# A change to a kernel

A Trainium2 kernel in raw Bass. Each change is traced through the code before it is run; then its result is given, and at the end why.

## The inputs

From the reference program:

~~~python
kernel_name = 'mk_sandwich_d1_jaxref_r4_d12b7d'
~~~

The reference program's inputs, by name, type and shape:

~~~text
L0_attn_query: float32 [8, 1024, 256]
L0_attn_mask: int32 [2, 512]
L0_attn_q_w: float32 [256, 256]
L0_attn_q_b: float32 [256]
L0_attn_k_w: float32 [256, 256]
L0_attn_k_b: float32 [256]
L0_attn_v_w: float32 [256, 256]
L0_attn_v_b: float32 [256]
L0_attn_out_w: float32 [256, 256]
L0_attn_out_b: float32 [256]
L0_ffn_gate_w: float32 [16, 256]
L0_ffn_w_gate: float32 [16, 256, 128]
L0_ffn_w_up: float32 [16, 256, 128]
L0_ffn_w_down: float32 [16, 128, 256]
L0_ffn_sw_gate: float32 [256, 128]
L0_ffn_sw_up: float32 [256, 128]
L0_ffn_sw_down: float32 [128, 256]
~~~

## The kernel

This version passes the check below. Parts that the changes do not touch are left out, as marked.

~~~python
import concourse.bass as bass
from concourse import mybir
from contextlib import ExitStack
BATCHES, SEQ, D = 8, 1024, 256
HEADS = 16
DH = D // HEADS
CH = 128
CHUNKS = SEQ // CH
HALF = SEQ // 2
HC = HALF // CH
KD = D // 128
QUADS = HEADS // 4
STEPS = 2 * QUADS
# ... lines 14 to 19 left out
TOKENS = BATCHES * SEQ
GROUP = 512
GROUPS = TOKENS // GROUP
EPS = 1e-5
RSQRT_SEED = 0x5F3759DF
F32 = mybir.dt.float32
F32R = mybir.dt.float32r
I32 = mybir.dt.int32
ALU = mybir.AluOpType
ACT = mybir.ActivationFunctionType
# ... lines 30 to 53 stand in the diff
def attention_stage(nc, x, x1, wq, wk, wv, wo, biases, ob, ident_dram):
    xv = x.rearrange("(n p) d -> p n d", p=CH)
    x1v = x1.rearrange("(n p) d -> p n d", p=CH)
    ctx = ExitStack()
    with ctx:
        def sb(name, shape, dt=F32):
            return ctx.enter_context(nc.sbuf_tensor(name, shape, dt))
        def pb(name, shape):
            return ctx.enter_context(nc.psum_tensor(name, shape, F32))
        def sem(name):
            return ctx.enter_context(nc.semaphore(name))
        ident = sb("ident", [128, 128])
        w_parts = {n: [sb(f"w{n}_hi", [128, KD, D], F32R), sb(f"w{n}_lo", [128, KD, D], F32R)] for n in "qkvo"}
        bias_raw = sb("bias_raw", [128, 3, KD])
        bias = sb("bias", [128, 3, KD])
        out_bias = sb("out_bias", [128, 2, D])
        x_in = sb("x_in", [128, CHUNKS, D])
        xT = [sb("xT_hi", [128, KD, SEQ], F32R), sb("xT_lo", [128, KD, SEQ], F32R)]
# ... lines 72 to 77 left out
        v_quad = [sb(f"v_quad{q}", [128, CHUNKS, 4 * VW + 16]) for q in range(QUADS)]
        probs = [sb(f"probs{i}", [128, 4, HALF]) for i in range(2)]
        row_max = [sb(f"row_max{f}", [128, 4 * HC]) for f in range(2)]
        shift_row = [sb(f"shift_row{f}", [4 * HC, CH], F32R) for f in range(2)]
        o_sb = sb("o_sb", [128, HALF])
# ... lines 83 to 101 stand in the diff
        o_bank = pb("o_bank", [128, HALF])
        job_bank = pb("job_bank", [128, 512])
        first_bank = [job_bank, o_bank]
        passed = {e: sem(f"passed_{e}") for e in ("dve", "pool", "sp")}
        const_loaded = sem("const_loaded")
        ones_set = sem("ones_set")
        stacks_set = sem("stacks_set")
        bias_set = sem("bias_set")
        weights_split = sem("weights_split")
# ... lines 111 to 118 stand in the diff
        pool_chain = sem("pool_chain")
        x1_stored = sem("x1_stored")
        stack_loaded = [sem(f"stack_loaded{q}") for q in range(QUADS)]
        v_copied = sem("v_copied")
        st_ready = sem("st_ready")
        exp_done = sem("exp_done")
        pv_done = sem("pv_done")
        smax_ready = sem("smax_ready")
        smax_read = sem("smax_read")
        recip_ready = sem("recip_ready")
        shift_loaded = sem("shift_loaded")
        o_stored = sem("o_stored")
# ... lines 131 to 136 stand in the diff
        block = ctx.enter_context(nc.Block())
        @block.sync
        def _(sp):
            sp.dma_start(x_in[:, :, :], xv[:, 0:CHUNKS, :]).then_inc(x_loaded, 16)
# ... lines 141 to 149 left out
            def load_stack(B, q, first):
                m = q // 2
                sp.wait_ge(job_read["QK"], nth("QK", B, 4 * m + 3))
                if not first:
                    sp.wait_ge(st_ready, 4 * (UNITS * (B - 1) + 16 * (q + 1)))
                for j in range(4):
                    h, p, base = 4 * q + j, j // 2, 64 * (j % 2)
                    src = slice(DH * (h % 8), DH * (h % 8) + DH)
                    for rows, pair in ((0, slice(0, 4, 2)), (16, slice(1, 3)), (48, slice(0, 4, 3))):
                        sp.dma_start(qk_stack[q][base + rows:base + rows + DH, p, :, :].bitcast(F32),
                                     qk_parts[src, m, pair, :].bitcast(F32)).then_inc(stack_loaded[q], 16)
                for base in (0, 64):
                    sp.dma_start(qk_stack[q][base + 32:base + 33, :, 0, :].bitcast(F32),
                                 qk_stack[q][base + 33:base + 34, :, 0, :].bitcast(F32)).then_inc(stack_loaded[q], 16)
# ... lines 164 to 170 left out
            def load_residual(B, f):
                wait_apart(sp, x1_stored, 16 * (2 * B + f + 1), passed["sp"])
                sp.dma_start(x_res[:, :, :], xv[:, bass.ds(B * CHUNKS + f * HC, HC), :]).then_inc(res_loaded, 16)
            def store_x1(B, f):
                wait_apart(sp, x1_ready, 2 * B + f + 2, passed["sp"])
                sp.dma_start(x1v[:, bass.ds(B * CHUNKS + f * HC, HC), :], x_res[:, :, :]).then_inc(x1_stored, 16)
# ... lines 177 to 182 left out
            def batch(b, first, last, next_last):
                if not first:
                    load_residual(b - 1, 0)
# ... lines 186 to 195 stand in the diff
                if not last:
# ... lines 197 to 212 stand in the diff
            store_x1(BATCHES - 1, 0)
            load_residual(BATCHES - 1, 1)
            store_x1(BATCHES - 1, 1)
            sp.wait_ge(x1_stored, 16 * (2 * BATCHES + 1))
        @block.tensor
        def _(pe):
            mm = nc.tensor.matmul
            before = []
# ... lines 221 to 242 left out
            def pv(U, S, s, kc):
                q = s // 2
                if kc == 0 and not (isinstance(S, int) and S == 0):
                    pe.wait_ge(o_stored, S)
                pe.wait_ge(exp_done, 4 * U + 4)
                for j in range(4):
# ... lines 249 to 259 stand in the diff
                    for c in range(HC):
                        last = nc.tensor.transpose(job_bank[:, c * CH:(c + 1) * CH],
# ... lines 262 to 276 stand in the diff
                elif kind == "SH":
                    pe.wait_ge(smax_read, 2 * CHUNKS * nth("SH", B, i))
                    last = nc.tensor.transpose(job_bank[0:4 * HC, 0:CH], row_max[i % 2][:, :], ident[:, :])
                elif kind == "OT":
                    pe.wait_ge(o_stored, nth("OT", B, i))
                    for c in range(HC):
                        last = nc.tensor.transpose(job_bank[:, c * CH:(c + 1) * CH], o_sb[:, c * CH:(c + 1) * CH], ident[:, :])
                elif kind == "CT":
                    f, k = i // 2, i % 2
                    pe.wait_ge(job_read["OT"], nth("OT", B, 6 + f))
                    for c in range(HC):
                        last = nc.tensor.transpose(job_bank[:, c * CH:(c + 1) * CH],
# ... lines 289 to 301 stand in the diff
                    pe.wait_ge(weights_split, 9)
                job(kind, 0, i, job_bank=first_bank[n % 2], banks=2)
            pe.wait_ge(job_read["QK"], nth("QK", 0, 7))
            before.clear()
# ... lines 306 to 316 left out
            def batch(b, first, last):
                for u in range(UNITS):
                    s, kc = u // CHUNKS, u % CHUNKS
# ... lines 320 to 341 left out
                    pv(U, S, s, kc)
                    scores(2)
# ... lines 344 to 352 stand in the diff
            for i in range(2):
                job("CT", BATCHES - 1, i)
            for i in range(2):
                job("OP", BATCHES - 1, i)
# ... lines 357 to 361 left out
        def _(act):
            def job(kind, B, i, job_bank=job_bank):
                act.wait_ge(job_ready[kind], nth(kind, B, i))
                if kind == "XT":
                    half, k = i // 2, i % 2
                    if not (isinstance(B, int) and B == 0):
                        act.wait_ge(job_ready["V"], nth("V", B - 1, 3))
                    nc.scalar.activation(xT[0][:, k, half * HALF:(half + 1) * HALF], job_bank[:, :],
                                         ACT.Identity).then_inc(job_hi["XT"], 1)
                elif kind == "QK":
                    m, half, n = i // 4, i // 2 % 2, i % 2
                    if i == 0 and not (isinstance(B, int) and B == 0):
                        act.wait_ge(stack_loaded[3], STACK_INC * B)
                    nc.scalar.activation(compact["qk"[n]][0][:, m, half * HALF:(half + 1) * HALF], job_bank[:, :],
                                         ACT.Identity, bias=bias[:, n, m:m + 1]).then_inc(job_hi["QK"], 1)
                elif kind == "V":
                    if i == 0 and not (isinstance(B, int) and B == 0):
                        act.wait_ge(v_copied, QUADS * B)
                    nc.scalar.activation(v_stage[:, 2 * i:2 * i + 2, :, 0:DH],
                                         job_bank[:, :].rearrange("p (c h d) -> p c h d", c=2, h=HEADS),
                                         ACT.Copy).then_inc(job_read["V"], 1)
                elif kind == "CT":
# ... lines 384 to 389 stand in the diff
            for n, (kind, i) in enumerate(FIRST_JOBS):
                job(kind, 0, i, first_bank[n % 2])
            for i in range(4):
                job("V", 0, i, first_bank[(i + 1) % 2])
            def store_o(S):
                act.wait_ge(pv_done, CHUNKS * S)
                if not (isinstance(S, int) and S == 1):
                    act.wait_ge(job_ready["OT"], S - 1)
                nc.scalar.activation(o_sb[:, :], o_bank[:, :], ACT.Copy).then_inc(o_stored, 1)
            def batch(b, first, last):
                for u in range(UNITS):
                    s, kc = u // CHUNKS, u % CHUNKS
                    U, S = UNITS * b + u, STEPS * b + s
                    for i in range(4):
                        act.wait_ge(st_ready, 4 * U + i + 1)
                        if i == 0 and U >= 2:
                            act.wait_ge(pv_done, U - 1)
                        nc.scalar.activation(probs[kc % 2][:, ORDER[i], :], st_bank[i % RING][:, :],
# ... lines 408 to 470 stand in the diff
                at = HC * (2 * p + e) + c
                v.reduce_max(row_max[s % 2][:, at:at + 1], sm_bank[e][:, :], AX_X).then_inc(smax_read, 1)
            def job(kind, B, i, job_bank=job_bank):
                if kind in ("XT", "QK", "CT"):
                    dve.wait_ge(job_hi[kind], nth(kind, B, i))
                    if kind == "XT":
                        half, k = i // 2, i % 2
                        at = (slice(None), k, slice(half * HALF, (half + 1) * HALF))
                        v.tensor_tensor(xT[1][at], job_bank[:, :], xT[0][at].bitcast(F32),
                                        ALU.subtract).then_inc(job_read[kind], 1)
                    else:
                        if kind == "QK":
                            m, half, n = i // 4, i // 2 % 2, i % 2
                            at = (slice(None), m, slice(half * HALF, (half + 1) * HALF))
                            hi, lo, col = compact["qk"[n]][0][at], compact["qk"[n]][1][at], bias[:, n, m:m + 1]
                        else:
                            k = i % 2
                            hi, lo, col = cT[0][:, k, :], cT[1][:, k, :], bias[:, 2, k:k + 1]
# ... lines 489 to 495 stand in the diff
                    f = i % 2
                    S = STEPS * B + i
                    if not (isinstance(S, int) and S < 2):
                        dve.wait_ge(shift_loaded, 64 * (S - 1))
                    v.tensor_scalar(shift_row[f][:, :], job_bank[0:4 * HC, 0:CH], -1.0, None,
                                    ALU.mult).then_inc(job_read["SH"], 1)
                elif kind == "OT":
                    q, f = i // 2, i % 2
                    S = STEPS * B + i
                    o4 = job_bank[:, :].rearrange("p (c j w) -> p c j w", c=HC, j=4)
                    v.reciprocal(recip[:, :, :, :], o4[:, :, :, DH:DH + 1]).then_inc(recip_ready, 1)
                    if q == 0 and not (isinstance(B, int) and B == 0):
                        dve.wait_ge(job_ready["CT"], nth("CT", B - 1, 2 * f + 1))
                    dve.wait_ge(recip_ready, S + 1)
# ... lines 510 to 528 stand in the diff
            v.tensor_copy(bias[:, 1:3, :], bias_raw[:, 1:3, :]).then_inc(bias_set, 1)
            dve.wait_ge(bias_set, 2)
            dve.wait_ge(weights_split, 1)
            raw = {"q": scaled[:, :, :], "k": w_raw["k"], "v": w_raw["v"], "o": w_raw["o"]}
            for n in "qkvo":
                v.tensor_copy(w_parts[n][0][:, :, :], raw[n]).then_inc(weights_split, 1)
# ... lines 535 to 540 left out
            for S in range(2):
                for kc in range(CHUNKS):
                    reduce(S, S, kc, 1)
                    reduce(S, S, kc, 0)
                if S == 0:
                    job("SH", 0, 0)
            def batch(b, first, last):
                for u in range(UNITS):
# ... lines 549 to 588 stand in the diff
            def set_stacks(q):
                g.memset(v_quad[q][:, :, :], 1.0).then_inc(stacks_set, 1)
# ... lines 591 to 601 stand in the diff
                    wait_apart(pool, pv_done, UNITS * (B - 1) + 16 * (q + 1), passed["pool"])
                g.tensor_copy(v_quad[q][:, :, 0:4 * VW].rearrange("p c (h w) -> p c h w", h=4),
# ... lines 604 to 616 stand in the diff
            for q in range(1, QUADS):
                set_stacks(q)
            wait_apart(pool, stacks_set, 5 * QUADS, passed["pool"])
            for q in range(3):
# ... lines 621 to 639 stand in the diff
    GC = GROUP // CH
    WC = 3 * D
    ctx = ExitStack()
    with ctx:
        def sb(name, shape, dt=F32):
            return ctx.enter_context(nc.sbuf_tensor(name, shape, dt))
        def pb(name, shape):
            return ctx.enter_context(nc.psum_tensor(name, shape, F32))
        def sem(name):
            return ctx.enter_context(nc.semaphore(name))
# ... lines 650 to 657 left out
        x_in = sb("f_x_in", [128, GC, D])
        x_res = sb("f_x_res", [128, GC, D])
        x_sq = sb("x_sq", [128, D])
        xT = [[sb(f"f_xT_hi{i}", [128, KD, GROUP], F32R), sb(f"f_xT_lo{i}", [128, KD, GROUP], F32R)] for i in range(2)]
        stats = sb("f_stats", [128, GC, 6])
        mv = sb("f_mv", [128, GC, 2])
        var, rstd, newton = sb("f_var", [128, GC]), sb("f_rstd", [128, GC]), sb("f_newton", [128, GC])
# ... lines 665 to 685 left out
        job_bank = pb("f_job_bank", [128, 512])
# ... lines 687 to 691 left out
        S = {n: sem(n) for n in names}
        w_loaded = [sem(f"w_loaded{i}") for i in range(2)]
        cb_loaded = [sem(f"cb_loaded{i}") for i in range(4)]
        passed = {e: sem(f"f_passed_{e}") for e in ("dve", "pool", "sp")}
# ... lines 696 to 698 left out
        ROUTE = 1 + 2 * GC + 4
        @block.sync
        def _(sp):
# ... lines 702 to 742 left out
            def group(g, first, last):
                for e in range(EXPERTS):
                    load_cb(g, e)
                    if first and e + INTERLEAVE < ALL_E:
                        load_w(e + INTERLEAVE)
                    if e == 1 and not first:
                        load_res(g - 1)
                    if e == 9 and not last:
                        wait_apart(sp, S["xT_ready"], KD * (g + 2), passed["sp"])
                        if isinstance(g, int):
                            if g + 2 < GROUPS:
                                load_x(g + 2)
                        else:
                            load_x(g + 2)
                    if e == 12 and not first:
# ... lines 758 to 770 stand in the diff
        @block.tensor
        def _(pe):
            mm = nc.tensor.matmul
            before = []
            READ = {"XT": "xT_read", "LG": "lg_read", "CB": "cbT_read", "GT": "gT_read"}
            NTH = {"XT": KD, "LG": 1, "CB": 1, "GT": KD}
            def take_bank(kind, g, i):
                if before:
                    k0, g0, i0 = before.pop()
# ... lines 780 to 843 left out
            def group(g, par, first, last):
                if not first:
                    before.clear()
                    before.append(("CB", g, 0))
                for e in range(ALL_E):
                    if e + 2 < ALL_E:
                        gu(g, par, e + 2, first)
                    elif not last:
                        gu(g + 1, 1 - par, e + 2 - ALL_E, False)
                    if not last and e in (4, 6):
                        xt(g + 1, 1 - par, (e - 4) // 2)
                    if not last and e == 8:
                        lg(g + 1, 1 - par)
# ... lines 857 to 869 stand in the diff
            def split_hi(e):
                act.wait_ge(w_loaded[e % 2], 48 * (e // 2 + 1))
                a_(w[0][:, e, :], w_raw[e % 2][:, :], ACT.Copy).then_inc(S["w_hi_ready"], 1)
            def xt_hi(g, par, k):
                act.wait_ge(S["xT_ready"], KD * g + k + 1)
                if not (isinstance(g, int) and g < 2):
                    act.wait_ge(S["gu_ready"], ALL_E * (g - 1))
                a_(xT[par][0][:, k, :], job_bank[:, :], ACT.Identity).then_inc(S["xT_hi_ready"], 1)
# ... lines 878 to 924 left out
            def group(g, par, first, last):
                for e in range(ALL_E):
                    silu(g, par, e)
                    if e > 0:
                        h_hi(g, par, e - 1)
                    elif not first:
                        h_hi(g - 1, 1 - par, ALL_E - 1)
                    if e == 1 and not first:
                        store_y(g - 1)
                    if first and e + INTERLEAVE < ALL_E:
                        split_hi(e + INTERLEAVE)
                    if not last:
                        if e in (5, 6):
                            squares(g + 1, 2 * (e - 5))
                            squares(g + 1, 2 * (e - 5) + 1)
                        if e in (7, 9):
# ... lines 941 to 953 stand in the diff
        def _(dve):
            v = nc.vector
# ... lines 956 to 959 left out
            def rsqrt_step(n, dst, var_, source, guard, tmp, chain, base):
                if not (isinstance(base, int) and base + n == 0):
                    dve.wait_ge(chain, base + n)
                if n == 0:
                    ins = v.tensor_scalar(var_, source, guard[0], None, guard[1])
                elif n == 1:
                    ins = v.tensor_scalar(dst.bitcast(I32), var_.bitcast(I32), 1, None, ALU.logical_shift_right)
                elif n == 2:
                    ins = v.tensor_scalar(dst.bitcast(I32), dst.bitcast(I32), -1, RSQRT_SEED, ALU.mult, ALU.add)
                elif n % 3 == 0:
                    ins = v.scalar_tensor_tensor(tmp, dst, -0.5, dst, ALU.mult, ALU.mult)
                elif n % 3 == 1:
                    ins = v.tensor_tensor(tmp, tmp, var_, ALU.mult)
                else:
                    ins = v.scalar_tensor_tensor(dst, tmp, 1.5, dst, ALU.add, ALU.mult)
                ins.then_inc(chain, 1)
# ... lines 976 to 1093 left out
            def group(g, par, first, last):
                for e in range(ALL_E):
# ... lines 1096 to 1120 left out
                    if not first:
                        if e == 4:
                            y_stats(g - 1)
# ... lines 1124 to 1136 stand in the diff
                y_rstd(GROUPS - 1, n)
        @block.gpsimd
        def _(pool):
            gp = nc.gpsimd
            def norm_x(g):
                wait_apart(pool, S["ln_chain"], LN * (g + 1), passed["pool"])
# ... lines 1143 to 1145 left out
            def finish(g):
                wait_apart(pool, S["y_chain"], LN * (g + 1), passed["pool"])
                for c in range(GC):
                    gp.tensor_scalar(y[:, c, :], y[:, c, :], mv_y[:, c, 0:1], rstd_y[:, c:c + 1],
                                     ALU.subtract, ALU.mult).then_inc(S["y_normed"], 1)
                wait_apart(pool, S["f_res_loaded"], 16 * (g + 1), passed["pool"])
                wait_apart(pool, S["y_normed"], GC * (g + 1), passed["pool"])
                gp.tensor_tensor(x_res[:, :, :], y[:, :, :], x_res[:, :, :], ALU.add).then_inc(S["out_ready"], 1)
            pool.sem_inc(S["out_ready"], 1)
            norm_x(0)
            def group(g, first, last):
                if not last:
# ... lines 1158 to 1167 stand in the diff
    import concourse.bacc as bacc
    from concourse.bass_utils import run_bass_kernel_spmd
# ... lines 1170 to 1190 left out
~~~

## The check

Each version is built for the chip and then run in the instruction-level simulator with its race detector on. The run must end, and the outputs must be finite and agree with the reference within bounds. A version can fail by a data race, a semaphore race, a deadlock, NaN or inf, wrong values, a read of memory that it has not written, or a refusal by the build. The simulator fills memory that was never written with NaN and refuses most reads of bytes that still belong to an earlier tile. The race detector takes semaphore waits and drains, with what follows from them, as order. Queue order serves between TensorE's matmuls and transposes, except in the row-tile case below; on another engine it does not order a compute instruction's write after an earlier compute instruction's read, whatever the distance. It also counts as data races, when nothing orders them, two engines on one PSUM bank and 32-partition quadrant, reads included; two matmuls from different row tiles of one tiling mode into one bank and quadrant; and two Pool instructions in which different Q7 cores both read or both write the same 16 partitions, the cores being counted from each operand's start partition. A wait on an engine's compute instruction covers its earlier compute instructions. Most reads of SBUF or PSUM bytes last written under another tensor's name are refused, padding included.

## Change 1, to the kernel above

~~~diff
--- before.py
+++ after.py
@@ -30,24 +30,28 @@
 AX_X = mybir.AxisListType.X
 PARTS = [(0, 0), (1, 0), (0, 1)]
 JOBS = {
-    0: ("CT", -1, 0), 2: ("OT", -1, 7), 3: ("CT", -1, 1), 5: ("OP", -1, 0), 7: ("OP", -1, 1),
-    11: ("CT", -1, 2), 12: ("CT", -1, 3), 45: ("OP", -1, 2), 46: ("OP", -1, 3),
-    23: ("XT", 1, 0), 24: ("XT", 1, 1), 27: ("XT", 1, 2), 28: ("XT", 1, 3),
-    29: ("QK", 1, 0), 30: ("QK", 1, 1), 31: ("QK", 1, 2), 32: ("QK", 1, 3),
-    35: ("QK", 1, 4), 36: ("QK", 1, 5), 37: ("QK", 1, 6), 38: ("QK", 1, 7),
-    39: ("V", 1, 0), 40: ("V", 1, 1), 43: ("V", 1, 2), 44: ("V", 1, 3),
+    0: ("CT", -1, 0, None), 3: ("CT", -1, 1, None), 12: ("CT", -1, 2, None), 13: ("CT", -1, 3, None),
+    2: ("OT", -1, 7, None),
+    23: ("XT", 1, 0, None), 24: ("XT", 1, 1, None), 27: ("XT", 1, 2, None), 28: ("XT", 1, 3, None),
 }
 for _s in range(STEPS):
-    JOBS[8 * _s + 1] = ("SH", 0, _s + 1)
+    JOBS[8 * _s + 1] = ("SH", 0, _s + 1, None)
     if _s:
-        JOBS[8 * _s + 2] = ("OT", 0, _s - 1)
-X_STATS = {2: 0, 5: 1, 7: 2, 9: 3, 10: 4, 14: 5, 15: 6, 16: 7}
-A_STATS = {29: 0, 30: 1, 47: 2, 48: 3}
-RSTD = {17: ("x", 0), 18: ("x", 3), 19: ("x", 6), 20: ("x", 9),
-        31: ("a0", 0), 32: ("a0", 3), 36: ("a0", 6), 37: ("a0", 9),
-        51: ("a1", 0), 52: ("a1", 3), 53: ("a1", 6), 54: ("a1", 9)}
+        JOBS[8 * _s + 2] = ("OT", 0, _s - 1, None)
+for _kind, _off, _i, _at in (
+        ("OP", -1, 0, (6, 7, 8, 11)), ("OP", -1, 2, (16, 19, 20, 21)),
+        ("QK", 1, 0, (29, 30, 31, 32, 35, 36, 37, 38)), ("V", 1, 0, (39, 40, 43, 44, 45, 46, 47, 48)),
+        ("QK", 1, 4, (51, 52, 53, 54, 55, 56, 59, 60))):
+    for _n, _u in enumerate(_at):
+        JOBS[_u] = (_kind, _off, _i + _n // 2, _n % 2)
+X_STATS = {0: 0, 2: 1, 5: 2, 6: 3, 7: 4, 8: 5, 9: 6, 12: 7}
+A_STATS = {10: (0, 0), 14: (0, 1), 17: (0, 2), 18: (0, 3), 22: (1, 0), 23: (1, 1), 26: (1, 2), 30: (1, 3)}
+SEEDS = {15: "x", 21: "a0", 32: "a1"}
 FIRST_JOBS = [("XT", i) for i in range(4)] + [("QK", i) for i in range(8)]
 PER_BATCH = {"XT": 4, "QK": 8, "V": 4, "SH": 8, "OT": 8, "CT": 4, "OP": 4}
+def skipped(job, first, last):
+    kind, off, i, part = job
+    return off == -1 and first or off == 1 and last or last and kind == "SH" and i == STEPS
 def wait_apart(engine, semaphore, value, passed):
     engine.wait_ge(semaphore, value)
     engine.sem_inc(passed, 1)
@@ -83,19 +87,19 @@
         recip = sb("recip", [128, HC, 4, 1])
         ctx_tok = [sb(f"ctx_tok{f}", [128, HC, D]) for f in range(2)]
         cT = [sb("cT_hi", [128, KD, HALF], F32R), sb("cT_lo", [128, KD, HALF], F32R)]
-        attn_out = sb("attn_out", [128, HC, D])
+        attn_out = [sb(f"attn_out{f}", [128, HC, D]) for f in range(2)]
         x_res = sb("x_res", [128, HC, D])
         stats = sb("stats", [128, CHUNKS, 6])
-        stats_a = sb("stats_a", [128, HC, 6])
-        scaled = sb("scaled", [128, KD, D])
+        stats_a = [sb(f"stats_a{f}", [128, HC, 6]) for f in range(2)]
+        scaled = x_res[:, 0:KD, :]
         mv_x = sb("mv_x", [128, CHUNKS, 2])
-        mv_a = sb("mv_a", [128, HC, 2])
+        mv_a = [sb(f"mv_a{f}", [128, HC, 2]) for f in range(2)]
         rstd_x = sb("rstd_x", [128, CHUNKS])
-        rstd_a = sb("rstd_a", [128, HC])
+        rstd_a = [sb(f"rstd_a{f}", [128, HC]) for f in range(2)]
         newton = sb("newton", [128, CHUNKS])
-        newton_a = sb("newton_a", [128, HC])
+        newton_a = [sb(f"newton_a{f}", [128, HC]) for f in range(2)]
         var_x = sb("var_x", [128, CHUNKS])
-        var_a = sb("var_a", [128, HC])
+        var_a = [sb(f"var_a{f}", [128, HC]) for f in range(2)]
         w_raw = {n: probs[0][:, i, :].rearrange("p (k d) -> p k d", k=KD) for i, n in enumerate("qkvo")}
         st_bank = [pb(f"st_bank{i}", [128, HALF]) for i in range(RING)]
         sm_bank = [pb(f"sm_bank{e}", [128, SEQ]) for e in range(2)]
@@ -111,8 +115,11 @@
         x_loaded = sem("x_loaded")
         x_normed = sem("x_normed")
         mean_x_ready = sem("mean_x_ready")
-        ln_x_chain = sem("ln_x_chain")
-        ln_a_chain = sem("ln_a_chain")
+        stats_x_done = sem("stats_x_done")
+        stats_a_done = sem("stats_a_done")
+        seed_chain = sem("seed_chain")
+        rstd_chain = sem("rstd_chain")
+        op_biased = sem("op_biased")
         mean_a_ready = sem("mean_a_ready")
         res_loaded = sem("res_loaded")
         x1_ready = sem("x1_ready")
@@ -131,6 +138,8 @@
         job_ready = {k: sem(f"{k}_ready") for k in PER_BATCH}
         job_read = {k: sem(f"{k}_read") for k in PER_BATCH}
         job_hi = {k: sem(f"{k}_hi") for k in ("XT", "QK", "CT")}
+        def seed_no(chain, B):
+            return 3 * B - 2 if chain == "x" and B else 0 if chain == "x" else 3 * B + 2 if chain == "a0" else 3 * B + 3
         def nth(kind, B, i):
             return B * PER_BATCH[kind] + (i + 1)
         STACK_INC = 16 * (4 * 3 + 2)
@@ -186,10 +195,15 @@
                 load_shift(b, 1)
                 if first:
                     sp.wait_ge(stacks_set, 5 * QUADS)
+                else:
+                    load_stack(b, 2, False)
                 load_stack(b, 3, first)
                 load_shift(b, 2)
                 load_shift(b, 3)
                 load_shift(b, 4)
+                if not first:
+                    store_x1(b - 1, 0)
+                    load_residual(b - 1, 1)
                 if not (last or next_last):
                     load_x(b + 2)
                 load_shift(b, 5)
@@ -197,16 +211,12 @@
                     load_stack(b + 1, 0, False)
                 load_shift(b, 6)
                 if not first:
-                    store_x1(b - 1, 0)
-                    load_residual(b - 1, 1)
+                    store_x1(b - 1, 1)
                 if not last:
                     load_stack(b + 1, 1, False)
                 load_shift(b, 7)
                 if not last:
-                    load_stack(b + 1, 2, False)
                     load_shift(b, 8)
-                if not first:
-                    store_x1(b - 1, 1)
             for b in range(BATCHES):
                 batch(b, b == 0, b == BATCHES - 1, b == BATCHES - 2)
             load_residual(BATCHES - 1, 0)
@@ -249,11 +259,13 @@
                     last = mm(o_bank[32 * j:32 * j + 32, :], v_quad[q][:, kc, VW * j:VW * j + 32],
                               probs[0 if kc % 2 == 0 else 1][:, j, :], start=(kc == 0), stop=(kc == CHUNKS - 1))
                 last.then_inc(pv_done, 1)
-            def job(kind, B, i, job_bank=job_bank, banks=1):
-                if len(before) == banks:
-                    k0, B0, i0 = before.pop(0)
-                    pe.wait_ge(job_read[k0], nth(k0, B0, i0))
-                before.append((kind, B, i))
+            def job(kind, B, i, part=None, job_bank=job_bank, banks=1):
+                if part != 1:
+                    if len(before) == banks:
+                        k0, B0, i0 = before.pop(0)
+                        pe.wait_ge(job_read[k0], nth(k0, B0, i0))
+                    before.append((kind, B, i))
+                parts = (0, 1) if part is None else (part,)
                 if kind == "XT":
                     half, k = i // 2, i % 2
                     pe.wait_ge(x_normed, B * CHUNKS + HC * (half + 1))
@@ -262,15 +274,18 @@
                                                    x_in[:, half * HC + c, k * 128:(k + 1) * 128], ident[:, :])
                 elif kind == "QK":
                     m, half, n = i // 4, i // 2 % 2, "qk"[i % 2]
-                    pe.wait_ge(job_read["XT"], nth("XT", B, 2 * half + 1))
+                    if part != 1:
+                        pe.wait_ge(job_read["XT"], nth("XT", B, 2 * half + 1))
+                    for k in parts:
+                        for t, (a, w) in enumerate(PARTS):
+                            last = mm(job_bank[:, :], w_parts[n][w][:, k, m * 128:(m + 1) * 128],
+                                      xT[a][:, k, half * HALF:(half + 1) * HALF],
+                                      start=(k == 0 and t == 0), stop=(k == KD - 1 and t == len(PARTS) - 1))
+                elif kind == "V":
+                    if part != 1:
+                        pe.wait_ge(job_read["XT"], nth("XT", B, 3))
                     steps = [(k, a, w) for k in range(KD) for a, w in PARTS]
-                    for t, (k, a, w) in enumerate(steps):
-                        last = mm(job_bank[:, :], w_parts[n][w][:, k, m * 128:(m + 1) * 128],
-                                  xT[a][:, k, half * HALF:(half + 1) * HALF], start=(t == 0), stop=(t == len(steps) - 1))
-                elif kind == "V":
-                    pe.wait_ge(job_read["XT"], nth("XT", B, 3))
-                    steps = [(k, a, w) for k in range(KD) for a, w in PARTS]
-                    for c in (2 * i, 2 * i + 1):
+                    for c in [2 * i + n for n in parts]:
                         for t, (k, a, w) in enumerate(steps):
                             last = mm(job_bank[:, (c % 2) * D:(c % 2 + 1) * D], xT[a][:, k, c * CH:(c + 1) * CH],
                                       w_parts["v"][w][:, k, :], start=(t == 0), stop=(t == len(steps) - 1))
@@ -289,13 +304,15 @@
                                                    ctx_tok[f][:, c, k * 128:(k + 1) * 128], ident[:, :])
                 else:
                     f, h = i // 2, i % 2
-                    pe.wait_ge(job_read["CT"], nth("CT", B, 2 * f + 1))
+                    if part != 1:
+                        pe.wait_ge(job_read["CT"], nth("CT", B, 2 * f + 1))
                     steps = [(k, a, w) for k in range(KD) for a, w in PARTS]
-                    for c in (2 * h, 2 * h + 1):
+                    for c in [2 * h + n for n in parts]:
                         for t, (k, a, w) in enumerate(steps):
                             last = mm(job_bank[:, (c % 2) * D:(c % 2 + 1) * D], cT[a][:, k, c * CH:(c + 1) * CH],
                                       w_parts["o"][w][:, k, :], start=(t == 0), stop=(t == len(steps) - 1))
-                last.then_inc(job_ready[kind], 1)
+                if part != 0:
+                    last.then_inc(job_ready[kind], 1)
             pe.wait_ge(const_loaded, 16 * 8)
             for n, (kind, i) in enumerate(FIRST_JOBS):
                 if (kind, i) == ("QK", 0):
@@ -344,9 +361,9 @@
                     maximum(0, 0)
                     maximum(0, 1)
                     scores(3)
-                    kind, off, i = JOBS.get(u, ("", 0, 0))
-                    if kind and not (off == -1 and first or off == 1 and last or last and kind == "SH" and i == STEPS):
-                        job(kind, b + off, i)
+                    if u in JOBS and not skipped(JOBS[u], first, last):
+                        kind, off, i, part = JOBS[u]
+                        job(kind, b + off, i, part)
             for b in range(BATCHES):
                 batch(b, b == 0, b == BATCHES - 1)
             job("OT", BATCHES - 1, 7)
@@ -384,6 +401,13 @@
                     k = i % 2
                     nc.scalar.activation(cT[0][:, k, :], job_bank[:, :], ACT.Identity,
                                          bias=bias[:, 2, k:k + 1]).then_inc(job_hi["CT"], 1)
+                elif kind == "OP":
+                    f, h = i // 2, i % 2
+                    if h == 0 and B > 0:
+                        act.wait_ge(x1_ready, 2 * B + f)
+                    nc.scalar.activation(attn_out[f][:, 2 * h:2 * h + 2, :],
+                                         job_bank[:, :].rearrange("p (c d) -> p c d", c=2),
+                                         ACT.Copy).then_inc(job_read["OP"], 1)
             act.wait_ge(weights_split, 9)
             act.wait_ge(bias_set, 2)
             act.wait_ge(ones_set, 1)
@@ -408,63 +432,51 @@
                                              ACT.Exp).then_inc(exp_done, 1)
                     if kc == 0 and not (first and s == 0):
                         store_o(S)
-                    if u - 1 in JOBS:
-                        kind, off, i = JOBS[u - 1]
-                        if kind in ("XT", "QK", "V", "CT") and not (off == -1 and first or off == 1 and last):
+                    if u - 1 in JOBS and not skipped(JOBS[u - 1], first, last):
+                        kind, off, i, part = JOBS[u - 1]
+                        if kind in ("XT", "QK", "V", "CT", "OP") and part != 0:
                             job(kind, b + off, i)
             for b in range(BATCHES):
                 batch(b, b == 0, b == BATCHES - 1)
             store_o(STEPS * BATCHES)
-            for i in range(4):
-                job("CT", BATCHES - 1, i)
+            for f in range(2):
+                for kind in ("CT", "OP"):
+                    for i in (2 * f, 2 * f + 1):
+                        job(kind, BATCHES - 1, i)
         @block.vector
         def _(dve):
             v = nc.vector
-            LN_X = CHUNKS + 12
-            LN_A = HC + 12
-            def rsqrt_step(n, dst, var, mv, tmp, chain, base):
-                if not (isinstance(base, int) and base + n == 0):
-                    dve.wait_ge(chain, base + n)
-                if n == 0:
-                    ins = v.tensor_scalar(var, mv, EPS, None, ALU.add)
-                elif n == 1:
-                    ins = v.tensor_scalar(dst.bitcast(I32), var.bitcast(I32), 1, None, ALU.logical_shift_right)
-                elif n == 2:
-                    ins = v.tensor_scalar(dst.bitcast(I32), dst.bitcast(I32), -1, RSQRT_SEED, ALU.mult, ALU.add)
-                elif n % 3 == 0:
-                    ins = v.scalar_tensor_tensor(tmp, dst, -0.5, dst, ALU.mult, ALU.mult)
-                elif n % 3 == 1:
-                    ins = v.tensor_tensor(tmp, tmp, var, ALU.mult)
-                else:
-                    ins = v.scalar_tensor_tensor(dst, tmp, 1.5, dst, ALU.add, ALU.mult)
-                ins.then_inc(chain, 1)
             def ln_x_stats(B, c):
                 if c == 0:
                     dve.wait_ge(x_loaded, 16 * (B + 1))
-                if not (isinstance(B, int) and B == 0):
-                    dve.wait_ge(x_normed, CHUNKS * B)
-                v.bn_stats(stats[:, c, :], x_in[:, c, :]).then_inc(ln_x_chain, 1)
+                    if B > 0:
+                        dve.wait_ge(x_normed, CHUNKS * B)
+                v.bn_stats(stats[:, c, :], x_in[:, c, :]).then_inc(stats_x_done, 1)
             def ln_x_aggr(B, c):
-                wait_apart(dve, ln_x_chain, LN_X * B + c + 1, passed["dve"])
+                wait_apart(dve, stats_x_done, CHUNKS * B + c + 1, passed["dve"])
                 v.bn_aggr(mv_x[:, c, :], stats[:, c, :]).then_inc(mean_x_ready, 1)
-            def ln_x_rstd(B, n):
-                if n == 0:
-                    dve.wait_ge(mean_x_ready, CHUNKS * (B + 1))
-                rsqrt_step(n, rstd_x[:, :], var_x[:, :], mv_x[:, :, 1], newton[:, :], ln_x_chain, LN_X * B + CHUNKS)
-            def ln_a_stats(B, i):
-                f, h = i // 2, i % 2
-                H = 2 * B + f
-                dve.wait_ge(job_read["OP"], nth("OP", B, i))
-                for c in (2 * h, 2 * h + 1):
-                    v.bn_stats(stats_a[:, c, :], attn_out[:, c, :]).then_inc(ln_a_chain, 1)
-                for c in (2 * h, 2 * h + 1):
-                    wait_apart(dve, ln_a_chain, LN_A * H + c + 1, passed["dve"])
-                    v.bn_aggr(mv_a[:, c, :], stats_a[:, c, :]).then_inc(mean_a_ready, 1)
-            def ln_a_rstd(B, f, n):
-                H = 2 * B + f
-                if n == 0:
-                    dve.wait_ge(mean_a_ready, HC * (H + 1))
-                rsqrt_step(n, rstd_a[:, :], var_a[:, :], mv_a[:, :, 1], newton_a[:, :], ln_a_chain, LN_A * H + HC)
+            def ln_a_stats(B, f, c):
+                wait_apart(dve, op_biased, PER_BATCH["OP"] * B + 2 * f + c // 2 + 1, passed["dve"])
+                if B > 0 and c == 0:
+                    dve.wait_ge(x1_ready, 2 * B + f)
+                v.bn_stats(stats_a[f][:, c, :], attn_out[f][:, c, :]).then_inc(stats_a_done, 1)
+            def ln_a_aggr(B, f, c):
+                wait_apart(dve, stats_a_done, HC * (2 * B + f) + c + 1, passed["dve"])
+                v.bn_aggr(mv_a[f][:, c, :], stats_a[f][:, c, :]).then_inc(mean_a_ready, 1)
+            def seed(n, var, mv, dst):
+                v.tensor_scalar(var, mv, EPS, None, ALU.add).then_inc(seed_chain, 1)
+                dve.wait_ge(seed_chain, 3 * n + 1)
+                v.tensor_scalar(dst.bitcast(I32), var.bitcast(I32), 1, None,
+                                ALU.logical_shift_right).then_inc(seed_chain, 1)
+                dve.wait_ge(seed_chain, 3 * n + 2)
+                v.tensor_scalar(dst.bitcast(I32), dst.bitcast(I32), -1, RSQRT_SEED, ALU.mult,
+                                ALU.add).then_inc(seed_chain, 1)
+            def seed_x(B):
+                dve.wait_ge(mean_x_ready, CHUNKS * (B + 1))
+                seed(seed_no("x", B), var_x[:, :], mv_x[:, :, 1], rstd_x[:, :])
+            def seed_a(B, f):
+                dve.wait_ge(mean_a_ready, HC * (2 * B + f + 1))
+                seed(seed_no(f"a{f}", B), var_a[f][:, :], mv_a[f][:, :, 1], rstd_a[f][:, :])
             def reduce(S, s, kc, e):
                 p, c = kc // HC, kc % HC
                 dve.wait_ge(smax_ready, 2 * (CHUNKS * S + kc) + (1 - e) + 1)
@@ -489,7 +501,7 @@
                         v.scalar_tensor_tensor(lo, job_bank[:, :], col, hi.bitcast(F32), ALU.add,
                                                ALU.subtract).then_inc(job_read[kind], 1)
                     return
-                if kind == "V":
+                if kind in ("V", "OP"):
                     return
                 dve.wait_ge(job_ready[kind], nth(kind, B, i))
                 if kind == "SH":
@@ -510,19 +522,12 @@
                     v.tensor_tensor(ctx_tok[f][:, :, 64 * q:64 * q + 64].rearrange("p c (j w) -> p c j w", j=4),
                                     o4[:, :, :, 0:DH], recip[:, :, :, :].to_broadcast([128, HC, 4, DH]),
                                     ALU.mult).then_inc(job_read["OT"], 1)
-                else:
-                    f, h = i // 2, i % 2
-                    if h == 0:
-                        dve.wait_ge(x1_ready, 2 * B + f + 1)
-                    v.tensor_tensor(attn_out[:, 2 * h:2 * h + 2, :], job_bank[:, :].rearrange("p (c d) -> p c d", c=2),
-                                    out_bias[:, :, :], ALU.add).then_inc(job_read["OP"], 1)
             v.memset(v_stage[:, :, :, :], 1.0).then_inc(ones_set, 1)
             for c in range(CHUNKS):
                 ln_x_stats(0, c)
             for c in range(CHUNKS):
                 ln_x_aggr(0, c)
-            for n in range(12):
-                ln_x_rstd(0, n)
+            seed_x(0)
             dve.wait_ge(const_loaded, 16 * 8)
             v.tensor_scalar(scaled[:, :, :], w_raw["q"], DH ** -0.5, None, ALU.mult).then_inc(weights_split, 1)
             v.tensor_scalar(bias[:, 0, :], bias_raw[:, 0, :], DH ** -0.5, None, ALU.mult).then_inc(bias_set, 1)
@@ -549,40 +554,39 @@
                     s, kc = u // CHUNKS, u % CHUNKS
                     S = STEPS * b + s
                     maxima = s + 2 < STEPS or not last
-                    if u - 1 in JOBS:
-                        kind, off, i = JOBS[u - 1]
-                        if not (off == -1 and first or off == 1 and last or last and kind == "SH" and i == STEPS):
+                    if u - 1 in JOBS and not skipped(JOBS[u - 1], first, last):
+                        kind, off, i, part = JOBS[u - 1]
+                        if part != 0:
                             job(kind, b + off, i)
                     if maxima:
                         reduce(S + 2, (s + 2) % STEPS, kc, 1)
                     if not last and u in X_STATS:
                         ln_x_stats(b + 1, X_STATS[u])
                     if not first and u in A_STATS:
-                        ln_a_stats(b - 1, A_STATS[u])
-                    if u in RSTD:
-                        chain, n0 = RSTD[u]
-                        for n in range(n0, n0 + 3):
-                            if n == n0 + 2 and maxima:
-                                reduce(S + 2, (s + 2) % STEPS, kc, 0)
-                            if chain == "x" and not last:
-                                ln_x_rstd(b + 1, n)
-                            elif chain != "x" and not first:
-                                ln_a_rstd(b - 1, int(chain[1]), n)
-                    elif maxima:
+                        ln_a_stats(b - 1, *A_STATS[u])
+                    if u in SEEDS:
+                        if SEEDS[u] == "x":
+                            if not last:
+                                seed_x(b + 1)
+                        elif not first:
+                            seed_a(b - 1, int(SEEDS[u][1]))
+                    if maxima:
                         reduce(S + 2, (s + 2) % STEPS, kc, 0)
                     if not last and u in X_STATS:
                         ln_x_aggr(b + 1, X_STATS[u])
+                    if not first and u in A_STATS:
+                        ln_a_aggr(b - 1, *A_STATS[u])
             for b in range(BATCHES):
                 batch(b, b == 0, b == BATCHES - 1)
             job("OT", BATCHES - 1, 7)
             for f in range(2):
                 job("CT", BATCHES - 1, 2 * f)
                 job("CT", BATCHES - 1, 2 * f + 1)
-                for i in (2 * f, 2 * f + 1):
-                    job("OP", BATCHES - 1, i)
-                    ln_a_stats(BATCHES - 1, i)
-                for n in range(12):
-                    ln_a_rstd(BATCHES - 1, f, n)
+                for c in range(HC):
+                    ln_a_stats(BATCHES - 1, f, c)
+                for c in range(HC):
+                    ln_a_aggr(BATCHES - 1, f, c)
+                seed_a(BATCHES - 1, f)
         @block.gpsimd
         def _(pool):
             g = nc.gpsimd
@@ -591,11 +595,29 @@
                 for p in range(2):
                     g.memset(q_stack[q][p][:, :].bitcast(F32), 0.0).then_inc(stacks_set, 1)
                     g.memset(k_stack[q][p][:, :].bitcast(F32), 1.0).then_inc(stacks_set, 1)
+            def rsqrt(n, dst, var, tmp):
+                wait_apart(pool, seed_chain, 3 * (n + 1), passed["pool"])
+                for i in range(3):
+                    if i:
+                        pool.wait_ge(rstd_chain, 12 * n + 4 * i)
+                    g.tensor_tensor(tmp, dst, dst, ALU.mult).then_inc(rstd_chain, 1)
+                    pool.wait_ge(rstd_chain, 12 * n + 4 * i + 1)
+                    g.tensor_tensor(tmp, tmp, var, ALU.mult).then_inc(rstd_chain, 1)
+                    pool.wait_ge(rstd_chain, 12 * n + 4 * i + 2)
+                    g.tensor_scalar(tmp, tmp, -0.5, 1.5, ALU.mult, ALU.add).then_inc(rstd_chain, 1)
+                    pool.wait_ge(rstd_chain, 12 * n + 4 * i + 3)
+                    g.tensor_tensor(dst, dst, tmp, ALU.mult).then_inc(rstd_chain, 1)
+                wait_apart(pool, rstd_chain, 12 * (n + 1), passed["pool"])
             def norm_x(B):
-                wait_apart(pool, ln_x_chain, (CHUNKS + 12) * (B + 1), passed["pool"])
+                rsqrt(seed_no("x", B), rstd_x[:, :], var_x[:, :], newton[:, :])
                 for c in range(CHUNKS):
                     g.tensor_scalar(x_in[:, c, :], x_in[:, c, :], mv_x[:, c, 0:1], rstd_x[:, c:c + 1],
                                     ALU.subtract, ALU.mult).then_inc(x_normed, 1)
+            def add_bias(B, f):
+                for h in range(2):
+                    wait_apart(pool, job_read["OP"], nth("OP", B, 2 * f + h), passed["pool"])
+                    at = attn_out[f][:, 2 * h:2 * h + 2, :]
+                    g.tensor_tensor(at, at, out_bias[:, :, :], ALU.add).then_inc(op_biased, 1)
             def copy_v(B, q, first):
                 wait_apart(pool, job_read["V"], nth("V", B, 3), passed["pool"])
                 if not first:
@@ -604,13 +626,13 @@
                               v_stage[:, :, 4 * q:4 * q + 4, :]).then_inc(v_copied, 1)
             def residual(B, f):
                 H = 2 * B + f
-                wait_apart(pool, ln_a_chain, (HC + 12) * (H + 1), passed["pool"])
+                rsqrt(seed_no(f"a{f}", B), rstd_a[f][:, :], var_a[f][:, :], newton_a[f][:, :])
                 for c in range(HC):
-                    g.tensor_scalar(attn_out[:, c, :], attn_out[:, c, :], mv_a[:, c, 0:1], rstd_a[:, c:c + 1],
+                    g.tensor_scalar(attn_out[f][:, c, :], attn_out[f][:, c, :], mv_a[f][:, c, 0:1], rstd_a[f][:, c:c + 1],
                                     ALU.subtract, ALU.mult).then_inc(pool_chain, 1)
                 wait_apart(pool, res_loaded, 16 * (H + 1), passed["pool"])
                 wait_apart(pool, pool_chain, HC * (H + 1), passed["pool"])
-                g.tensor_tensor(x_res[:, :, :], attn_out[:, :, :], x_res[:, :, :], ALU.add).then_inc(x1_ready, 1)
+                g.tensor_tensor(x_res[:, :, :], attn_out[f][:, :, :], x_res[:, :, :], ALU.add).then_inc(x1_ready, 1)
             pool.sem_inc(x1_ready, 1)
             set_stacks(0)
             norm_x(0)
@@ -621,19 +643,22 @@
                 copy_v(0, q, True)
             def batch(b, first, last):
                 copy_v(b, 3, first)
+                if not first:
+                    add_bias(b - 1, 0)
                 if not last:
                     norm_x(b + 1)
                 if not first:
                     residual(b - 1, 0)
+                    add_bias(b - 1, 1)
+                    residual(b - 1, 1)
                 if not last:
                     for q in range(3):
                         copy_v(b + 1, q, False)
-                if not first:
-                    residual(b - 1, 1)
             for b in range(BATCHES):
                 batch(b, b == 0, b == BATCHES - 1)
-            residual(BATCHES - 1, 0)
-            residual(BATCHES - 1, 1)
+            for f in range(2):
+                add_bias(BATCHES - 1, f)
+                residual(BATCHES - 1, f)
 def expert_stage(nc, x1, out, comb_dram, gate_w, w_gate, w_up, w_down, sw_gate, sw_up, sw_down, ident_dram):
     x1v = x1.rearrange("(n p) d -> p n d", p=CH)
     outv = out.rearrange("(n p) d -> p n d", p=CH)
@@ -758,13 +783,8 @@
                         store_out(g - 1)
                 if not last:
                     store_comb(g + 1)
-            group(0, True, False)
-            with sp.Fori(1, GROUPS - 3, 2) as g:
-                group(g, False, False)
-                group(g + 1, False, False)
-            group(GROUPS - 3, False, False)
-            group(GROUPS - 2, False, False)
-            group(GROUPS - 1, False, True)
+            for g in range(GROUPS):
+                group(g, g == 0, g == GROUPS - 1)
             load_res(GROUPS - 1)
             store_out(GROUPS - 1)
             sp.wait_ge(S["out_stored"], 16 * (GROUPS + 1))
@@ -857,13 +877,8 @@
                     down(g, par, e)
                     if not last and e == 13:
                         cbt(g + 1)
-            group(0, 0, True, False)
-            with pe.Fori(1, GROUPS - 3, 2) as g:
-                group(g, 1, False, False)
-                group(g + 1, 0, False, False)
-            group(GROUPS - 3, 1, False, False)
-            group(GROUPS - 2, 0, False, False)
-            group(GROUPS - 1, 1, False, True)
+            for g in range(GROUPS):
+                group(g, g % 2, g == 0, g == GROUPS - 1)
         @block.scalar
         def _(act):
             a_ = nc.scalar.activation
@@ -941,13 +956,8 @@
                             xt_hi(g + 1, 1 - par, (e - 7) // 2)
                         if e == 12:
                             tanh(g + 1)
-            group(0, 0, True, False)
-            with act.Fori(1, GROUPS - 3, 2) as g:
-                group(g, 1, False, False)
-                group(g + 1, 0, False, False)
-            group(GROUPS - 3, 1, False, False)
-            group(GROUPS - 2, 0, False, False)
-            group(GROUPS - 1, 1, False, True)
+            for g in range(GROUPS):
+                group(g, g % 2, g == 0, g == GROUPS - 1)
             h_hi(GROUPS - 1, 1, ALL_E - 1)
             store_y(GROUPS - 1)
         @block.vector
@@ -1124,13 +1134,8 @@
                         if e in (4, 5, 6):
                             for n in range(4):
                                 y_rstd(g - 1, 4 * (e - 4) + n)
-            group(0, 0, True, False)
-            with dve.Fori(1, GROUPS - 3, 2) as g:
-                group(g, 1, False, False)
-                group(g + 1, 0, False, False)
-            group(GROUPS - 3, 1, False, False)
-            group(GROUPS - 2, 0, False, False)
-            group(GROUPS - 1, 1, False, True)
+            for g in range(GROUPS):
+                group(g, g % 2, g == 0, g == GROUPS - 1)
             h_lo(GROUPS - 1, 1, ALL_E - 1)
             y_stats(GROUPS - 1)
             for n in range(12):
@@ -1158,10 +1163,8 @@
                     norm_x(g + 1)
                 if not first:
                     finish(g - 1)
-            group(0, True, False)
-            with pool.Fori(1, GROUPS - 1) as g:
-                group(g, False, False)
-            group(GROUPS - 1, False, True)
+            for g in range(GROUPS):
+                group(g, g == 0, g == GROUPS - 1)
             finish(GROUPS - 1)
 def kernel(**inputs):
     import numpy as np
~~~

### Trace

1. Hunks in order.
 - Tables: `JOBS` entries become `(kind, off, i, part)`. OP, QK and V are split into two parts at listed units. `RSTD` becomes `SEEDS`, `X_STATS` and `A_STATS` move, and `skipped` is new.
 - Buffers: `attn_out`, `stats_a`, `mv_a`, `rstd_a`, `newton_a` and `var_a` are doubled. `scaled` becomes a slice of `x_res`.
 - Semaphores: `ln_x_chain` and `ln_a_chain` go. `stats_x_done`, `stats_a_done`, `seed_chain`, `rstd_chain`, `op_biased` and the function `seed_no` come.
 - SP: `load_stack(b, 2)` moves into its own batch; `store_x1` and `load_residual` move earlier.
 - PE: `job` takes `part`, and the bank wait and `job_ready` become conditional.
 - ACT: OP is evacuated into `attn_out[f]`.
 - DVE: only three seed instructions per rsqrt; OP is dropped.
 - Pool: three Newton steps, `add_bias`, and a new batch order.
 - Expert stage: `Fori` loops become Python loops on all five engines.

2. `scaled = x_res[:, 0:KD, :]`: who else writes those bytes early? DVE writes them with the `DH ** -0.5` multiply and reads them through `raw["q"]`, under the same tensor. The first DMA into them is `load_residual(0, 0)` in SP's batch 1. SP's batch 0 runs `load_stack(1, 0, False)` first, which waits on `job_read["QK"]` at `nth("QK", 1, 3)`. DVE increments that long after the weight split, and a wait on an engine's compute instruction covers its earlier compute instructions. Closed.

3. Opening seed. `seed_no("x", 0)` is 0. DVE makes three increments, waiting 1 and 2 in between, which leaves `seed_chain` at 3. Pool's `rsqrt(0, ...)` waits 3, makes twelve increments with waits 1 to 11 between them, then 12. All its operands are SBUF tensors starting at partition 0, so each Q7 core keeps its own partitions. `norm_x(0)` follows. Sound.

4. Batch 0 statistics. At unit 0, `ln_x_stats(1, 0)` waits `x_loaded` 32 and `x_normed` 8, so `x_in` is loaded, and Pool has finished with `mv_x` and `rstd_x`. Each `bn_aggr` waits `stats_x_done` at 8 + c + 1. At unit 15, `seed_x(1)` uses number 3 - 2 = 1: its waits are 4 and 5, with the count going 3 to 6. Sound.

5. Are split QK and V jobs safe in batch 0? The listed pairs are QK (29,30), (31,32), (35,36), (37,38); V (39,40), (43,44), (45,46), (47,48); QK again (51,52), (53,54), (55,56), (59,60). SH sits at 8s+1 (33, 41, 49, 57) and OT at 8s+2 (34, 42, 50, 58), so none falls inside a pair. QK's `start` is true only at k == 0, t == 0, and the second part continues that group in the same bank. V's second part starts on other columns once the first group is complete; per the Trainium skill's PSUM page `first_mm` clears bits and not data, so the first half survives. Closed.

6. QK 4 to 7 now read `xT` after V, while ACT's XT guard waits only on `job_ready["V"]`. Can XT of the next batch overwrite `xT` early? ACT first waits `job_ready["XT"]`, set by a later PE instruction than those QK matmuls; the skill's TensorE page has MATMULs complete in program order. Closed.

7. The same pair test for OP. `("OP", -1, 0, (6, 7, 8, 11))` gives i=0 part 0 at 6, i=0 part 1 at 7, i=1 part 0 at 8, and i=1 part 1 at 11. Between 8 and 11 stand `JOBS[9] = ("SH", 0, 2, None)` and `JOBS[10] = ("OT", 0, 0, None)`, from the loop with `_s` = 1. Nothing overwrites keys 9 or 10. Likewise OP i=2 lies at 16 and 19, around SH at 17 and OT at 18. Does the shared `job_bank` survive that?

8. PE in batch 1, with OP skipped throughout batch 0. Unit 6: OP 0 part 0 enters `before`. Unit 7: part 1 increments `job_ready["OP"]` to 1. ACT reads the bank at its unit 8 (`u - 1` = 7, part 1), making `job_read["OP"]` 1. PE unit 8: OP 1 part 0 pops `("OP", 0, 0)`, waits `job_read["OP"]` >= 1, appends `("OP", 0, 1)`, issues matmuls for c = 2, and does not increment, because of `if part != 0:`.

9. PE unit 9: SH has `part` None, so `if part != 1:` holds and `len(before) == banks` is 1 == 1. It pops `("OP", 0, 1)` and executes `pe.wait_ge(job_read["OP"], 2)`.
 The only increment of that semaphore is ACT's OP activation, which for i=1 first waits `job_ready["OP"]` >= `nth("OP", 0, 1)` = 2. That second increment comes from OP 1 part 1, in PE's unit 11, behind the wait in PE's own instruction stream. ACT also reaches that job only at unit 12, which needs scores PE has not issued.
 PE waits on ACT and ACT on PE, on every schedule. Had the wait been absent, SH and OT would have overwritten the half result.

10. Numbering of later seeds. Batch 1's DVE order is unit 15 `seed_x(2)`, unit 21 `seed_a(0, 0)`, unit 32 `seed_a(0, 1)`. `seed_no` gives 3*2 - 2 = 4, then 2, then 3. Before unit 15 `seed_chain` stands at 6, from x0 and x1. The first instruction makes it 7, then `dve.wait_ge(seed_chain, 13)` needs six increments that only later DVE code makes. Pool's batch 1 likewise calls `norm_x(2)` before `residual(0, 0)`: `rsqrt(4, ...)` waits `seed_chain` 15. A second certain hang, independent of the first.

11. Remaining places, briefly. `add_bias` waits `job_read["OP"]` and increments `op_biased`, which `ln_a_stats` awaits. ACT's rewrite of `attn_out[f]` waits `x1_ready` at 2B + f, and with Pool's initial increment that covers `residual(B - 1, f)`. The expert loops keep parity g % 2, as the old calls 1, 0, ..., 1 did. Growth in SBUF is mainly one 4 KiB `attn_out` less 2 KiB for `scaled`; the total cannot be formed from the printed lines.

12. Weighing: the prologue and batch 0 traced clean. The first fault met is PE's wait at batch 1, unit 9, caused by OP 1 being split around SH and OT; the seed numbering would stop DVE and Pool at unit 15 in any case. Both are certain, and no value or race fault was found ahead of them. The forecast is a deadlock.

Verdict before the run: it deadlocks (chance of passing: 2 in 100).

### Result

The version deadlocked.

~~~text
DeadlockException: Deadlock detected!
simulate(): machine quiescent with 5 timeline(s) still parked — deadlock:
  Core 0: PE waits for ACT, ACT waits for PE.
  Core 0: PE is stuck at I-2978 (EventSemaphore, just before kernel.py:294): OP_read (Sem147) is 1 and must be >= 2. ACT I-14285 (Activation, kernel.py:408) would add 1, but comes 10 instructions after I-14267, where ACT is stuck; 30 more instructions would add to it.
  Core 0: ACT is stuck at I-14267 (EventSemaphore, just before kernel.py:431): st_ready (Sem126) is 300 and must be >= 301. PE I-2981 (Matmult, kernel.py:239) would add 1, but comes 2 instructions after I-2978, where PE is stuck; 1747 more instructions would add to it.
  Core 0: SP is stuck at I-250 (DMACopy, kernel.py:178): SH_read (Sem144) is 10 and must be >= 11. DVE I-19332 (TensorScalarPtr, kernel.py:512) would add 1, but comes 1 instruction after I-19331, where DVE is stuck; 53 more instructions would add to it.
  Core 0: DVE is stuck at I-19331 (EventSemaphore, just before kernel.py:512): SH_ready (Sem137) is 10 and must be >= 11. PE I-2979 (Matmult, kernel.py:294) would add 1, but comes 1 instruction after I-2978, where PE is stuck; 53 more instructions would add to it.
  Core 0: PL is stuck at I-22457 (EventSemaphore, just before kernel.py:620): OP_read (Sem147) is 1 and must be >= 2. ACT I-14285 (Activation, kernel.py:408) would add 1, but comes 10 instructions after I-14267, where ACT is stuck; 30 more instructions would add to it.
~~~

## Trying a fix

Step 9 found it: OP_read is 1 and must be >= 2, PE's wait before SH at unit 9, with OP 1 split over units 8 and 11. OP 2, split over 16 and 19, repeats the slip. Step 10's seed numbers hang next, so seed_no must follow DVE and Pool order.

~~~diff
--- before.py
+++ after.py
@@ -40,5 +40,5 @@
         JOBS[8 * _s + 2] = ("OT", 0, _s - 1, None)
 for _kind, _off, _i, _at in (
-        ("OP", -1, 0, (6, 7, 8, 11)), ("OP", -1, 2, (16, 19, 20, 21)),
+        ("OP", -1, 0, (5, 6, 7, 8)), ("OP", -1, 2, (15, 16, 19, 20)),
         ("QK", 1, 0, (29, 30, 31, 32, 35, 36, 37, 38)), ("V", 1, 0, (39, 40, 43, 44, 45, 46, 47, 48)),
         ("QK", 1, 4, (51, 52, 53, 54, 55, 56, 59, 60))):
@@ -140,5 +140,7 @@
         job_hi = {k: sem(f"{k}_hi") for k in ("XT", "QK", "CT")}
         def seed_no(chain, B):
-            return 3 * B - 2 if chain == "x" and B else 0 if chain == "x" else 3 * B + 2 if chain == "a0" else 3 * B + 3
+            if chain == "x":
+                return B + 2 * max(B - 2, 0)
+            return 2 * B + min(B + 3, BATCHES) + int(chain[1])
         def nth(kind, B, i):
             return B * PER_BATCH[kind] + (i + 1)
~~~

No job now stands between two parts: the pairs are 5-6, 7-8, 15-16 and 19-20, on free units after their CT jobs. The seeds number x 0, 1, 2, 5 to 17 and a 3, 4, 6, 7 to 22, 23, as both engines issue them, the last two batches included. No space is added. The risk is a race or wait in left-out SP or PE lines that the early deadlock hid. Chance of passing: 82 in 100.

The patched version passed the check.

The run confirms both edits together: with no job between the halves of an OP job, and seeds numbered in issue order, the kernel passes the simulator; the patched version was not run on a chip. The patch cures the fault. It adds no wait, and only moves OP slots and renumbers seeds, so the split jobs, doubled buffers and shared Newton steps all stay. Neither edit was tested alone.

## Why change 1 failed

The deciding rule comes from the code: `before` holds one entry for the one job bank, put in at part 0, while `job_ready` rises only with part 1. Any job between the two parts waits for a reading that part 1 must first make possible. Before the change each job ran whole in one unit, so the entry popped always belonged to a job whose matmuls had all been issued.

The seeds have a rule of their own: the x and attention reciprocal square roots now share `seed_chain` and `rstd_chain`, so a seed's number has to be its place in the order in which DVE and Pool issue seeds. Earlier each kind had its own chain, counted by `LN_X * B` or `LN_A * H`, and the order between the kinds did not matter.

A chip would hang as well: the Trainium skill's debugging page lists unsatisfiable semaphore waits as a cause of hangs.

The trace in hindsight. The forecast was right, by the real cause. Steps 7 to 9 decided it, and step 10 found the second fault.

That second fault was not reached by the first run, since DVE stopped at the SH of unit 9. The code bears it out: `seed_no("x", 2)` = 4 makes DVE wait for 13 when `seed_chain` is 7. In the patched version x of batch 2 has number 2, so the wait is 7. Step 11's space total rested on left-out lines; the simulator run shows that the build fitted.

To carry over. When a job that owns a single PSUM bank is split over schedule slots, list all slots in order and check that no other job on that bank falls between its parts, since that job's bank wait needs the unfinished part. When seeds that share one semaphore are numbered by formula, compare the numbers with the order in which the engine issues them.
